# A change to a kernel

A Trainium2 kernel in Tile for eight cores. Each change is traced through the code before it is run; then its result is given, and at the end why.

## The inputs

From the reference program:

~~~python
kernel_name = 'mk_adaln_d1_jaxref_r4_478657'
~~~

The reference program's inputs, by name, type and shape, before any split over the cores:

~~~text
L0_attn_x: bfloat16 [8, 1024, 256]
L0_attn_W_in: bfloat16 [256, 512]
L0_attn_b_in: bfloat16 [512]
L0_attn_conv_w: bfloat16 [256, 1, 4]
L0_attn_conv_b: bfloat16 [256]
L0_attn_W_bc: bfloat16 [256, 32]
L0_attn_b_bc: bfloat16 [32]
L0_attn_W_dt: bfloat16 [256, 256]
L0_attn_b_dt: bfloat16 [256]
L0_attn_A_log: bfloat16 [256, 16]
L0_attn_D: bfloat16 [256]
L0_attn_W_out: bfloat16 [256, 256]
L0_attn_b_out: bfloat16 [256]
L0_attn_ln_g: bfloat16 [256]
L0_attn_ln_b: bfloat16 [256]
L0_ffn_ln_g: bfloat16 [256]
L0_ffn_ln_b: bfloat16 [256]
L0_ffn_aw1: bfloat16 [256, 1024]
L0_ffn_ab1: bfloat16 [1024]
L0_ffn_aw2: bfloat16 [1024, 256]
L0_ffn_ab2: bfloat16 [256]
L0_ffn_gate_w: bfloat16 [256, 6]
L0_ffn_gate_b: bfloat16 [6]
L0_ffn_ew1: bfloat16 [6, 256, 512]
L0_ffn_eb1: bfloat16 [6, 512]
L0_ffn_ew2: bfloat16 [6, 512, 256]
L0_ffn_eb2: bfloat16 [6, 256]
L0_ffn_gens: bfloat16 [4, 256, 256]
L0_ffn_gc_w: bfloat16 [512, 1]
L0_ffn_gc_b: bfloat16 [1]
L0_c: bfloat16 [8, 256]
L0_wmod: bfloat16 [256, 1536]
~~~

## The kernel

This version passes the check below. Parts that the changes do not touch are left out, as marked.

~~~python
import math
import concourse.bass as bass
import concourse.tile as tile
from concourse import masks, mybir
F32 = mybir.dt.float32
FH = mybir.dt.float16
BF = mybir.dt.bfloat16
A = mybir.AluOpType
AF = mybir.ActivationFunctionType
PSUM = bass.MemoryType.PSUM
CHUNKS = [256, 384, 256, 128]
LA = 2
GRP = 4
T = 1024
D = 256
E = 6
NS = 16
NG = 4
NQ = NS // NG
EPS = 1e-5
EXPM_SQ = 2
EXPM_Q = 6
# ... lines 23 to 28 left out
def kernel(tc, ins, outs):
    nc = tc.nc
    out = outs[0]
    I = {k[3:]: v for k, v in ins.items()}
    from contextlib import ExitStack
    with ExitStack() as es:
        const = es.enter_context(tc.tile_pool(name="const", bufs=1))
        work = es.enter_context(tc.tile_pool(name="work", bufs=1))
        ps = es.enter_context(tc.tile_pool(name="ps", bufs=1, space=PSUM))
        def ct(shape, dt, name):
            return const.tile(shape, dt, name=name)
        def row_bc(name, n, parts=128, eng=None):
            t = ct([parts, n], BF, "rb_" + name)
            src = I[name]
            ap = src[:] if len(src.shape) == 1 else src[:, :].rearrange("a b -> (a b)")
            (eng or nc.sync).dma_start(out=t[:], in_=ap[None, :].broadcast_to([parts, n]))
            return t
        def col(name, k, parts=128, eng=None):
            t = ct([parts, k], BF, "c_" + name)
            src = I[name]
            ap = src[:] if len(src.shape) == 1 else src[:, :].rearrange("a b -> (a b)")
            (eng or nc.sync).dma_start(out=t[:], in_=ap.rearrange("(k p) -> p k", p=parts))
            return t
        bounds = []
        t0 = 0
        for c in CHUNKS:
            bounds.append((t0, c))
            t0 += c
        assert t0 == T
        NC = len(CHUNKS)
# ... lines 59 to 102 stand in the diff
        nc.gpsimd.tensor_copy(idb[:], idf[:])
        ones = ct([1, 512], BF, "ones")
        nc.gpsimd.memset(ones[:], 1.0)
        ind5 = ct([5, 516], BF, "ind5")
        nc.gpsimd.memset(ind5[:], 1.0)
        nc.gpsimd.affine_select(
            out=ind5[:], in_=ind5[:], compare_op=A.is_ge, fill=0.0, base=-3, pattern=[[1, 516]], channel_multiplier=1
        )
        n1T = ct([128, 2, 4 + T], BF, "n1T")
        nc.gpsimd.memset(n1T[:, :, 0:4], 0.0)
        hlast = ct([128, 2, NQ, NG], BF, "hlast")
        def mm(shape, dt=F32, name="mm"):
            return ps.tile(shape, dt, name=name, tag="mm", bufs=2)
# ... lines 116 to 128 stand in the diff
                nc.vector.bn_aggr(mv[:, j], st[:, j])
# ... lines 130 to 135 stand in the diff
                nc.tensor.matmul(
                    modc[:, i : i + 1], wmod[:, k, i * 128 : (i + 1) * 128], sc[:, k : k + 1],
                    start=(k == 0), stop=(k == 1),
                )
        mc = ct([128, 4], F32, "mc")
        wk = work.tile([128, 4, 2, D], BF, name="wk", tag="wb", bufs=1)
        bias5 = ct([5, D], BF, "bias5")
        F0 = {}
        def front_ln(ci):
            t0, tn = bounds[ci]
            nt = tn // 128
            j0 = t0 // 128
            mv = stats([xt[:, j0 + j, :] for j in range(nt)], nt, "1")
            F0[ci] = (mv, rstd_of(mv, nt, "1"))
        def front_n1(ci):
            t0, tn = bounds[ci]
            nt = tn // 128
            j0 = t0 // 128
            mv, rs = F0[ci]
            n1 = w_([128, nt, D], BF, "n1")
            for j in range(nt):
                nc.vector.tensor_scalar(
                    n1[:, j], xt[:, j0 + j], mv[:, j, 0:1], rs[:, j : j + 1], A.subtract, A.mult
                )
            pt = mm([128, 2, tn], BF, name="ptr")
            for j in range(nt):
                for k in range(2):
                    nc.tensor.transpose(pt[:, k, j * 128 : (j + 1) * 128], n1[:, j, k * 128 : (k + 1) * 128], idb[:])
            F0[ci] = pt
        def front_h(ci):
            t0, tn = bounds[ci]
            pt = F0[ci]
            for k in range(2):
# ... lines 169 to 189 stand in the diff
            s = S[ci]
            p = mm([32, tn], name="pbc")
            for k in range(2):
                nc.tensor.matmul(p[:], w_bc[:, k], s["xc"][:, k], start=(k == 0), stop=(k == 1))
            bc = w_([32, tn], BF, "bc")
            nc.vector.tensor_scalar(bc[:], p[:], b_bc[:, 0:1], None, A.add)
            bcd = nc.dram_tensor(f"bcd{ci}", [32, tn], BF)
            nc.sync.dma_start(out=bcd[:, :], in_=bc[:])
            s["bcd"] = bcd
        def front_gate(ci):
            t0, tn = bounds[ci]
            s = S[ci]
            sg = ct([128, 2, tn], BF, f"sg{ci}")
            for cti in range(2):
                p = mm([128, tn], name="pgate")
                cs = slice(D + cti * 128, D + (cti + 1) * 128)
                nc.tensor.matmul(p[:], bin5[0:1, cs], ones[:, 0:tn], start=True, stop=False)
                for k in range(2):
# ... lines 208 to 219 stand in the diff
                    nc.tensor.matmul(
# ... lines 221 to 229 stand in the diff
        def bcload(gi):
            ci, nq, cti = U[gi]
            t0, tn = bounds[ci]
            b = w_([128, 2, NG, tn], BF, "BC", 3)
            for q in range(2):
                r0 = q * 16 + nq * NG
                nc.sync.dma_start(
                    out=b[:, q].rearrange("p n t -> p (n t)"),
                    in_=S[ci]["bcd"][r0 : r0 + NG, :]
                    .rearrange("n t -> (n t)")[None, :]
                    .broadcast_to([128, NG * tn]),
                )
            UD[gi]["BC"] = UD[gi + 1]["BC"] = b
        def exps(gi):
            ci, nq, cti = U[gi]
            t0, tn = bounds[ci]
            dA = w_([128, NG, tn + 2], FH, "dA", 2 * GRP)
            nc.vector.memset(dA[:, :, 0:2], 0.0)
            for n in range(NG):
# ... lines 249 to 268 stand in the diff
            h = w_([128, NG, tn + 2], BF, "h", 2)
            d = UD[gi]
            nc.vector.tensor_tensor_scan(
                h[:].rearrange("p n t -> p (n t)"),
                d["dA"][:].rearrange("p n t -> p (n t)"),
                d["uB"][:].rearrange("p n t -> p (n t)"),
                0.0,
                A.mult,
                A.add,
            )
            d["h"] = h
        def carry(gi):
            ci, nq, cti = U[gi]
            if ci + 1 < NC:
                nc.gpsimd.tensor_copy(hlast[:, cti, nq], UD[gi]["h"][:, :, CHUNKS[ci] + 1])
        def gmul(gi):
            d = UD[gi]
            nc.vector.tensor_tensor(d["uB"][:, :, 2:], d["h"][:, :, 2:], d["BC"][:, 1], A.mult)
        def ysum(gi):
            ci, nq, cti = U[gi]
            t0, tn = bounds[ci]
            s = S[ci]
            if nq == 0:
                p = ps.tile([128, tn], F32, name="py", tag="py", bufs=2)
                s.setdefault("py", []).append(p)
                nc.tensor.matmul(p[:], diagd[:, cti], s["xc"][:, cti], start=True, stop=False)
            p = s["py"][cti]
            for n in range(NG):
                nc.tensor.matmul(
                    p[:], idb[:], UD[gi]["uB"][:, n, 2:], start=False, stop=(nq == NQ - 1 and n == NG - 1)
# ... lines 299 to 301 left out
        def late_loads():
# ... lines 303 to 316 left out
            nc.sync.dma_start(out=W["eb1"][:], in_=I["ffn_eb1"][:, :].rearrange("e (k p) -> p (e k)", p=128))
            W["ab2"] = row_bc("ffn_ab2", D, parts=1)
            W["gcr"] = row_bc("ffn_gc_w", 2 * D)
            W["gcb"] = row_bc("ffn_gc_b", 1, parts=1)
            W["eb2"] = ct([E, D], BF, "eb2")
            nc.sync.dma_start(out=W["eb2"][:], in_=I["ffn_eb2"][:, :])
            W["aw2"] = ct([128, 8, D], BF, "aw2")
            nc.sync.dma_start(out=W["aw2"][:], in_=I["ffn_aw2"][:, :].rearrange("(k p) m -> p k m", p=128))
        def late_loads2():
            W["aw1"] = ct([128, 2, 4 * D], BF, "aw1")
            nc.sync.dma_start(out=W["aw1"][:], in_=I["ffn_aw1"][:, :].rearrange("(k p) m -> p k m", p=128))
            W["ew1"] = ct([128, E, 2, 512], BF, "ew1")
            W["ew2"] = ct([128, E, 4, D], BF, "ew2")
            for e in range(E):
                nc.sync.dma_start(
                    out=W["ew1"][:, e], in_=I["ffn_ew1"][e, :, :].rearrange("(k p) m -> p k m", p=128)
                )
        def late_loads3():
            for e in range(E):
                nc.sync.dma_start(
                    out=W["ew2"][:, e], in_=I["ffn_ew2"][e, :, :].rearrange("(k p) m -> p k m", p=128)
                )
        P = {}
        modr = ct([128, 6, D], BF, "modr")
        def prep_mod():
            screp = ct([128, 2, 128], BF, "screp")
            nc.vector.tensor_copy(screp[:], sc[:, :, None].broadcast_to([128, 2, 128]))
            for i in range(1, 3):
                p = mm([128, 512], name="modp")
                for k in range(2):
# ... lines 347 to 353 stand in the diff
            nc.vector.tensor_scalar(sgn[:], row, 0.0, 2.0, A.is_ge, A.mult)
            nc.vector.tensor_scalar(sgn[:], sgn[:], -1.0, None, A.add)
            nc.vector.tensor_tensor(pos[:], row, sgn[:], A.mult)
            nc.vector.tensor_scalar(pos[:], pos[:], 0.25, None, A.max)
            nc.vector.tensor_tensor(pos[:], pos[:], sgn[:], A.mult)
            return pos
        def prep_tail():
            ga = clampsign(modr[:, 2], "ga")
            gb = clampsign(modr[:, 5], "gb")
            gag = ct([128, D], BF, "gag")
            gab = ct([128, D], BF, "gab")
            nc.vector.tensor_tensor(gag[:], ga[:], W["alng"][:], A.mult)
            nc.vector.tensor_tensor(gab[:], ga[:], W["alnb"][:], A.mult)
            cb1 = ct([128, D], BF, "cb1")
            nc.vector.tensor_scalar(cb1[:], modr[:, 4], 1.0, None, A.add)
# ... lines 369 to 371 left out
            P.update(gag=gag, gab=gab, cb1=cb1, gb=gb, fl=fl)
        def prep_z(part):
# ... lines 374 to 378 left out
            for m in range(4 * part, 4 * part + 4):
                nc.vector.tensor_tensor_reduce(
                    junk[:], aw2[:, m], gcr[:, 0:D], 1.0, 0.0, A.mult, A.add, vz[:, m : m + 1]
# ... lines 382 to 387 left out
            nc.vector.tensor_tensor_reduce(junk[0:1, :], W["ab2"][:], gcr[0:1, 0:D], 1.0, 0.0, A.mult, A.add, zb[:])
            zbb = ct([1, 1], BF, "zbb")
            nc.vector.tensor_tensor(zbb[:], zb[:], W["gcb"][:], A.add)
            ab2g = ct([1, D], BF, "ab2g")
            nc.vector.tensor_tensor(ab2g[:], W["ab2"][:], P["gb"][0:1, :], A.mult)
            P.update(vzb=vzb, zbb=zbb, ab2g=ab2g)
        def prep_aw2(half):
            aw2 = W["aw2"]
            hs = slice(half * 2, half * 2 + 2)
            nc.gpsimd.tensor_tensor(aw2[:, hs], aw2[:, hs], P["gb"][:, None, :].broadcast_to([128, 2, D]), A.mult)
        def expm():
            exbuf = work.tile([128, 8, 2, D], F32, name="exbuf", tag="every", bufs=1)
            slots = dict(eB=0, eBT=1, eB2T=2, eX=3, eXT=6, eY0=1, eYT0=7)
            slots.update({f"eX{q}": 4 + q % 2 for q in range(EXPM_Q)})
            def xt_(name):
                return exbuf[:, slots[name]]
            B = xt_("eB")
            BT = xt_("eBT")
            nc.vector.tensor_scalar(B, gens[:], 1.0 / (1 << EXPM_SQ), None, A.mult)
            def transp(dst, src):
                p = mm([128, 2, D], name="ptr32")
                for i in range(2):
                    for k in range(2):
# ... lines 411 to 417 stand in the diff
                    for k in range(2):
                        nc.tensor.matmul(
                            p[:, i], lT[:, k, i * 128 : (i + 1) * 128], r[:, k], start=(k == 0),
                            stop=(k == 1 and diag is None),
                        )
                    if diag is not None:
                        nc.tensor.matmul(
                            p[:, i, i * 128 : (i + 1) * 128], idf[:], diag, start=False, stop=True
                        )
                return p
# ... lines 428 to 442 stand in the diff
            yield
            for q in range(EXPM_Q - 2, -1, -1):
                p = prod(B2T, X, diag=cIs[q])
                X2 = xt_(f"eX{q}")
                nc.vector.scalar_tensor_tensor(X2, B, cf[2 * q + 1], p[:], A.mult, A.add)
                X = X2
                yield
# ... lines 450 to 452 left out
            for sidx in range(EXPM_SQ):
# ... lines 454 to 461 left out
                nc.scalar.copy(Y, prod(XT, X)[:])
                yield
                nc.scalar.copy(YT, prod(X, XT)[:])
                X, XT = Y, YT
                yield
            ev = work.tile([128, 8, 4 * D], BF, name="ev", tag="every", bufs=1)
            mine = send_[:].rearrange("p a b -> p (a b)")
            with tc.collective(replica_groups=[list(range(8))], shared_outs=[ev[:]], sems=1) as cc:
                (recv,) = cc.sems
                inc = cc.remote_dma_broadcast_einops(ev[:], mine, remote_sem=recv, repeat="R p f -> S p R f")
# ... lines 472 to 496 left out
        def ln_steps(ci):
            t0, tn = bounds[ci]
# ... lines 499 to 506 left out
                    nc.vector.tensor_tensor(y2[:, cti], s["py"][cti][:], s["sg"][:, cti], A.mult)
# ... lines 508 to 570 left out
            def l6():
# ... lines 572 to 574 left out
                for k in range(2):
                    nc.vector.tensor_scalar(
                        n4T[:, k], s["pt"][:, k], fl[:, k : k + 1], fl[:, 2 + k : 3 + k], A.mult, A.add
                    )
                s.update(n4T=n4T, base=x1)
            def l7():
                h2, x1 = s["h2"], s["x1"]
                nc.gpsimd.tensor_tensor(h2[:], h2[:], bcx(P["gb"]), A.mult)
                nc.gpsimd.tensor_tensor(x1[:], h2[:], x1[:], A.add)
            return [l0, l1, l2, l3, l4, l5, l6, l7]
        def ffn_fns(ci):
            t0, tn = bounds[ci]
            nt = tn // 128
            s = S[ci]
            def logits():
                n4T = s["n4T"]
                pl = mm([128, nt, 8], name="pl")
                for j in range(nt):
                    nc.tensor.matmul(pl[:, j, 0:E], ones[:, 0:128], W["gate_b"][:], start=True, stop=False)
                    for k in range(2):
                        nc.tensor.matmul(
                            pl[:, j, 0:E], n4T[:, k, j * 128 : (j + 1) * 128], W["gate_w"][:, k], start=False,
                            stop=(k == 1),
                        )
                lg = w_([128, nt, 8], F32, "lg")
                nc.gpsimd.memset(lg[:], -1e30)
                s["pl"], s["lg"] = pl, lg
            def route1():
                lg, pl = s["lg"], s["pl"]
                nc.vector.tensor_copy(lg[:, :, 0:E], pl[:, :, 0:E])
# ... lines 605 to 627 stand in the diff
                for j in range(nt):
                    nc.tensor.transpose(pw[:, j * 128 : (j + 1) * 128], wtk[:, j], idb[:])
                s["pw"] = pw
            def route3():
                wT = w_([E, tn], BF, "wT", 2)
                nc.vector.tensor_copy(wT[:], s["pw"][:])
                wd = nc.dram_tensor(f"wd{ci}", [E, tn], BF)
                nc.sync.dma_start(out=wd[:, :], in_=wT[:])
                wb = w_([128, E, tn], BF, "wb")
                nc.sync.dma_start(
                    out=wb[:].rearrange("p n t -> p (n t)"),
                    in_=wd[:, :].rearrange("n t -> (n t)")[None, :].broadcast_to([128, E * tn]),
                )
                s.update(wT=wT, wb=wb)
            def abel(lo, hi):
                for m in range(lo, hi):
                    if m == 0:
                        s["ha"] = work.tile([128, 8, tn], BF, name="ha", tag="ha", bufs=2)
                    p = ps.tile([128, tn], F32, name="phid", tag="hid", bufs=2)
                    for k in range(2):
                        nc.tensor.matmul(
                            p[:], W["aw1"][:, k, m * 128 : (m + 1) * 128], s["n4T"][:, k], start=(k == 0),
                            stop=(k == 1),
                        )
                    nc.scalar.activation(s["ha"][:, m], p[:], AF.Gelu, bias=W["ab1"][:, m : m + 1])
            def hid(e):
                he = work.tile([128, 4, tn], BF, name="he", tag="he", bufs=3)
                s.setdefault("he", {})[e] = he
                for m in range(4):
                    p = ps.tile([128, tn], F32, name="phid", tag="hid", bufs=2)
                    for k in range(2):
                        nc.tensor.matmul(
                            p[:], W["ew1"][:, e, k, m * 128 : (m + 1) * 128], s["n4T"][:, k], start=(k == 0),
                            stop=(k == 1),
                        )
                    nc.scalar.activation(he[:, m], p[:], AF.Gelu, bias=W["eb1"][:, e * 4 + m : e * 4 + m + 1])
            def wmul(e, eng=None):
                he = s["he"][e]
                (eng or nc.vector).tensor_tensor(
                    he[:], he[:], s["wb"][:, e][:, None, :].broadcast_to([128, 4, tn]), A.mult
                )
            def second(e):
# ... lines 670 to 682 left out
            def fin_m():
                mT = w_([128, 2, tn], BF, "mT")
                for i in range(2):
                    nc.scalar.copy(mT[:, i], s["pm"][i][:])
                s["mT"] = mT
                s["ot"] = w_([128, nt, D], BF, "ot", 2)
                s["tz"] = w_([128, nt, 3], F32, "tz", 2)
                s["pa"] = {}
            def fin_a(j):
                mT = s["mT"]
                ha = s["ha"]
# ... lines 694 to 698 left out
                for m in range(8):
                    nc.tensor.matmul(pa[:, 0], ha[:, m, ts], W["aw2"][:, m], start=False, stop=(m == 7))
                    nc.tensor.matmul(pz[:], ha[:, m, ts], P["vzb"][:, m : m + 1], start=False, stop=False)
# ... lines 702 to 705 left out
                nc.scalar.activation(tz[:, j, 0:1], pz[:], AF.Tanh, scale=0.5)
                s["pa"][j] = pa
            def fin_b(j):
                tz = s["tz"]
                pa = s["pa"][j]
                nc.vector.tensor_scalar(tz[:, j, 1:2], tz[:, j, 0:1], 0.5, 0.5, A.mult, A.add)
                nc.vector.tensor_scalar(tz[:, j, 2:3], tz[:, j, 0:1], -0.5, 0.5, A.mult, A.add)
                tmp = w_([128, D], BF, "tmp", 2)
                nc.vector.scalar_tensor_tensor(tmp[:], pa[:, 0], tz[:, j, 2:3], s["base"][:, j], A.mult, A.add)
                nc.vector.scalar_tensor_tensor(s["ot"][:, j], pa[:, 1], tz[:, j, 1:2], tmp[:], A.mult, A.add)
            def send():
                every = w_([128, 8, nt * D], BF, "every")
                mine = s["ot"][:].rearrange("p a b -> p (a b)")
                with tc.collective(replica_groups=[list(range(8))], shared_outs=[every[:]], sems=1) as cc:
                    (recv,) = cc.sems
                    inc = cc.remote_dma_broadcast_einops(every[:], mine, remote_sem=recv, repeat="R p f -> S p R f")
                    cc.wait_inc(recv, inc, acquire=[every[:]])
                for r in range(8):
                    nc.sync.dma_start(
                        out=out[r, t0 : t0 + tn, :].rearrange("(j p) d -> p j d", p=128),
                        in_=every[:, r].rearrange("p (j d) -> p j d", j=nt),
                    )
            class Fns:
                pass
            f = Fns()
            f.logits, f.route1, f.route2, f.route3 = logits, route1, route2, route3
# ... lines 732 to 842 stand in the diff
~~~

## The check

Each version is built for the chip and then run in the instruction-level simulator with its race detector on. The run must end, and the outputs must be finite and agree with the reference within bounds. A version can fail by a data race, a semaphore race, a deadlock, NaN or inf, wrong values, a read of memory that it has not written, or a refusal by the build. The simulator fills memory that was never written with NaN and refuses most reads of bytes that still belong to an earlier tile. Tile gives a tile its slot at its first write; tiles of one tag take their slots in the order in which the code first writes them, while other ready work may be reordered; a deadlock over slots is found when the kernel is built.

## Change 1, to the kernel above

~~~diff
--- before.py
+++ after.py
@@ -59,44 +59,56 @@
         S = [dict() for _ in CHUNKS]
         nt0 = CHUNKS[0] // 128
         sched = es.enter_context(tc.manual_schedule())
-        ccol = ct([128, 2], BF, "ccol")
-        nc.sync.dma_start(out=ccol[:], in_=I["c"][0, :].rearrange("(k p) -> p k", p=128))
         xt = ct([128, 8, D], BF, "xt")
         xr = I["attn_x"][0, :, :].rearrange("(j p) d -> p j d", p=128)
         nc.sync.dma_start(out=xt[:, 0:nt0, :], in_=xr[:, 0:nt0, :])
-        wmod = work.tile([128, 2, 6 * D], BF, name="wmod", tag="ha", bufs=2)
-        wmr = I["wmod"][:, :].rearrange("(k p) m -> p k m", p=128)
-        nc.sync.dma_start(out=wmod[:, :, 0 : 2 * D], in_=wmr[:, :, 0 : 2 * D])
+        ccol = ct([128, 2], BF, "ccol")
+        nc.scalar.dma_start(out=ccol[:], in_=I["c"][0, :].rearrange("(k p) -> p k", p=128))
         w_in = work.tile([128, 2, 2 * D], BF, name="w_in", tag="h2", bufs=1)
-        nc.sync.dma_start(out=w_in[:], in_=I["attn_W_in"][:, :].rearrange("(k p) m -> p k m", p=128))
+        winr = I["attn_W_in"][:, :].rearrange("(k p) m -> p k m", p=128)
+        nc.sync.dma_start(out=w_in[:, :, 0:D], in_=winr[:, :, 0:D])
         cwb = work.tile([128, D, 4], BF, name="cwb", tag="he", bufs=3)
         nc.sync.dma_start(
             out=cwb[:].rearrange("p c k -> p (c k)"),
             in_=I["attn_conv_w"][:, :, :].rearrange("c o k -> (c o k)")[None, :].broadcast_to([128, 4 * D]),
         )
+        wmod = work.tile([128, 2, 6 * D], BF, name="wmod", tag="ha", bufs=2)
+        wmr = I["wmod"][:, :].rearrange("(k p) m -> p k m", p=128)
+        nc.sync.dma_start(out=wmod[:, :, 0 : 2 * D], in_=wmr[:, :, 0 : 2 * D])
+        a_log = ct([128, 2, NS], BF, "a_log")
+        nc.scalar.dma_start(out=a_log[:], in_=I["attn_A_log"][:, :].rearrange("(k p) n -> p k n", p=128))
         cw5 = ct([5, D], BF, "cw5")
         cb5 = ct([5, D], BF, "cb5")
         nc.vector.memset(cw5[:], 0.0)
         nc.vector.memset(cb5[:], 0.0)
         with nc.allow_non_contiguous_dma(reason="tiny transposed conv taps"):
-            nc.sync.dma_start(out=cw5[0:4, :], in_=I["attn_conv_w"][:, :, :].rearrange("c o k -> (o k) c"))
-        nc.sync.dma_start(out=cb5[4:5, :], in_=I["attn_conv_b"][:][None, :])
-        bin5 = row_bc("attn_b_in", 2 * D, parts=5)
+            nc.scalar.dma_start(out=cw5[0:4, :], in_=I["attn_conv_w"][:, :, :].rearrange("c o k -> (o k) c"))
+        nc.scalar.dma_start(out=cb5[4:5, :], in_=I["attn_conv_b"][:][None, :])
+        bin5 = row_bc("attn_b_in", 2 * D, parts=5, eng=nc.scalar)
         w_bc = ct([128, 2, 32], BF, "w_bc")
         nc.sync.dma_start(out=w_bc[:], in_=I["attn_W_bc"][:, :].rearrange("(k p) m -> p k m", p=128))
         b_bc = col("attn_b_bc", 1, parts=32)
         w_dt = ct([128, 2, D], BF, "w_dt")
         nc.sync.dma_start(out=w_dt[:], in_=I["attn_W_dt"][:, :].rearrange("(k p) m -> p k m", p=128))
         b_dt = col("attn_b_dt", 2)
-        a_log = ct([128, 2, NS], BF, "a_log")
-        nc.sync.dma_start(out=a_log[:], in_=I["attn_A_log"][:, :].rearrange("(k p) n -> p k n", p=128))
+        nc.sync.dma_start(out=xt[:, nt0:8, :], in_=xr[:, nt0:8, :])
+        nc.sync.dma_start(out=w_in[:, :, D:], in_=winr[:, :, D:])
         d_col = col("attn_D", 2)
-        nc.sync.dma_start(out=xt[:, nt0:8, :], in_=xr[:, nt0:8, :])
         gens = ct([128, 2, D], BF, "gens")
         epst = ct([128, 1], F32, "epst")
         nc.gpsimd.memset(epst[:], EPS)
         mhalf = ct([128, 1], F32, "mhalf")
         nc.gpsimd.memset(mhalf[:], -0.5)
+        mone = ct([128, 1], F32, "mone")
+        nc.gpsimd.memset(mone[:], -1.0)
+        ebase = ct([128, 1], F32, "ebase")
+        nc.gpsimd.memset(ebase[:], math.e)
+        wz = ct([128, 512], BF, "wz")
+        nc.vector.memset(wz[:], 0.0)
+        def warm(n):
+            p = ps.tile([128, 512], F32, name="warm", tag="moe0", bufs=1)
+            for i in range(n):
+                nc.tensor.matmul(p[:], wz[:, 0:128], wz[:], start=True, stop=True)
         idf = ct([128, 128], F32, "idf")
         masks.make_identity(nc, idf[:])
         idb = ct([128, 128], BF, "idb")
@@ -116,13 +128,13 @@
         def w_(shape, dt, name, bufs=1):
             return work.tile(shape, dt, name=name, tag=name, bufs=bufs)
         def rstd_of(mv, nt, name):
-            rs = w_([128, nt], F32, "rs_" + name)
+            rs = w_([128, nt], F32, "rs_" + name, 4 if name == "1" else 1)
             nc.gpsimd.tensor_tensor(rs[:], mv[:, :, 1], epst[:].broadcast_to([128, nt]), A.add)
             nc.gpsimd.tensor_tensor(rs[:], rs[:], mhalf[:].broadcast_to([128, nt]), A.pow)
             return rs
         def stats(src, nt, name):
             st = w_([128, nt, 6], F32, "st_" + name)
-            mv = w_([128, nt, 2], F32, "mv_" + name)
+            mv = w_([128, nt, 2], F32, "mv_" + name, 4 if name == "1" else 1)
             for j in range(nt):
                 nc.vector.bn_stats(st[:, j], src[j])
             for j in range(nt):
@@ -130,6 +142,11 @@
             return mv
         sc = ct([128, 2], BF, "sc")
         nc.scalar.activation(sc[:], ccol[:], AF.Silu)
+        an = ct([128, 2, NS], F32, "an")
+        nc.scalar.activation(an[:], a_log[:], AF.Exp)
+        sil = ct([128, 1], BF, "sil")
+        nc.scalar.activation(sil[:], sc[:, 0:1], AF.Silu)
+        warm(11)
         modc = mm([128, 4], name="modc")
         for i in range(4):
             for k in range(2):
@@ -169,21 +186,30 @@
                 nc.vector.tensor_scalar(
                     n1T[:, k, 4 + t0 : 4 + t0 + tn], pt[:, k], mc[:, 2 + k : 3 + k], mc[:, k : k + 1], A.mult, A.add
                 )
-        def front_conv(ci):
+        def front_conv_mm(ci, tags=(None, None)):
             t0, tn = bounds[ci]
             s = S[ci]
-            xc = ct([128, 2, tn], BF, f"xc{ci}")
+            s["pc"] = []
             for cti in range(2):
-                p = mm([128, tn], name="pconv")
+                if tags[cti] is None:
+                    p = mm([128, tn], name="pconv")
+                else:
+                    p = ps.tile([128, tn], F32, name="pconv", tag=tags[cti], bufs=2 if tags[cti] == "hid" else 1)
                 cs = slice(cti * 128, (cti + 1) * 128)
                 nc.tensor.matmul(p[:], bias5[:, cs], ind5[:, min(t0, 4) : min(t0, 4) + tn], start=True, stop=False)
-                for tap in range(4):
-                    for k in range(2):
+                for k in range(2):
+                    for tap in range(4):
                         o = 4 + t0 - 3 + tap
                         nc.tensor.matmul(
                             p[:], wk[:, tap, k, cs], n1T[:, k, o : o + tn], start=False, stop=(tap == 3 and k == 1)
                         )
-                nc.scalar.activation(xc[:, cti], p[:], AF.Silu)
+                s["pc"].append(p)
+        def front_silu(ci):
+            t0, tn = bounds[ci]
+            s = S[ci]
+            xc = ct([128, 2, tn], BF, f"xc{ci}")
+            for cti in range(2):
+                nc.scalar.activation(xc[:, cti], s["pc"][cti][:], AF.Silu)
             s["xc"] = xc
         def front_bc(ci):
             t0, tn = bounds[ci]
@@ -208,12 +234,11 @@
                     nc.tensor.matmul(p[:], w_in[:, k, cs], n1T[:, k, 4 + t0 : 4 + t0 + tn], start=False, stop=(k == 1))
                 nc.scalar.activation(sg[:, cti], p[:], AF.Silu)
             s["sg"] = sg
-        def front_dt(ci, ueng):
+        def front_dt(ci):
             t0, tn = bounds[ci]
             s = S[ci]
             xc = s["xc"]
             dt_ = ct([128, 2, tn], F32, f"dt{ci}")
-            u = ct([128, 2, tn], BF, f"u{ci}")
             for cti in range(2):
                 p = mm([128, tn], name="pdt")
                 for k in range(2):
@@ -221,9 +246,14 @@
                         p[:], w_dt[:, k, cti * 128 : (cti + 1) * 128], xc[:, k], start=(k == 0), stop=(k == 1)
                     )
                 nc.scalar.activation(dt_[:, cti], p[:], AF.Softplus, bias=b_dt[:, cti : cti + 1])
+            s["dt"] = dt_
+        def front_u(ci, ueng):
+            t0, tn = bounds[ci]
+            s = S[ci]
+            u = ct([128, 2, tn], BF, f"u{ci}")
             for cti in range(2):
-                ueng.tensor_tensor(u[:, cti], dt_[:, cti], xc[:, cti], A.mult)
-            s.update(dt=dt_, u=u)
+                ueng.tensor_tensor(u[:, cti], s["dt"][:, cti], s["xc"][:, cti], A.mult)
+            s["u"] = u
         U = [(ci, nq, cti) for ci in range(NC) for nq in range(NQ) for cti in range(2)]
         UD = [dict() for _ in U]
         NU = len(U)
@@ -249,20 +279,24 @@
                 nn = nq * NG + n
                 nc.scalar.activation(dA[:, n, 2:], S[ci]["dt"][:, cti], AF.Exp, scale=an[:, cti, nn : nn + 1])
             UD[gi]["dA"] = dA
-        def ubmul(gi, eng):
+        def ubmul(gi, eng, half=None):
             ci, nq, cti = U[gi]
             t0, tn = bounds[ci]
             BC = UD[gi]["BC"]
-            uB = w_([128, NG, tn + 2], BF, "uB", 4)
-            if ci == 0:
-                nc.gpsimd.memset(uB[:, :, 0:2], 0.0)
-            else:
-                nc.gpsimd.memset(uB[:, :, 0:1], 0.0)
-                nc.gpsimd.tensor_copy(uB[:, :, 1], hlast[:, cti, nq])
+            if half in (None, 0):
+                uB = w_([128, NG, tn + 2], BF, "uB", 4)
+                UD[gi]["uB"] = uB
+                if ci == 0:
+                    nc.gpsimd.memset(uB[:, :, 0:2], 0.0)
+                else:
+                    nc.gpsimd.memset(uB[:, :, 0:1], 0.0)
+                    nc.gpsimd.tensor_copy(uB[:, :, 1], hlast[:, cti, nq])
+            uB = UD[gi]["uB"]
+            ns = slice(0, NG) if half is None else slice(half * NG // 2, (half + 1) * NG // 2)
+            nn = NG if half is None else NG // 2
             eng.tensor_tensor(
-                uB[:, :, 2:], BC[:, 0], S[ci]["u"][:, cti][:, None, :].broadcast_to([128, NG, tn]), A.mult
+                uB[:, ns, 2:], BC[:, 0, ns], S[ci]["u"][:, cti][:, None, :].broadcast_to([128, nn, tn]), A.mult
             )
-            UD[gi]["uB"] = uB
         def scan(gi):
             ci, nq, cti = U[gi]
             t0, tn = bounds[ci]
@@ -347,7 +381,7 @@
                     nc.tensor.matmul(
                         p[:], screp[:, k], wmod[:, k, i * 512 : (i + 1) * 512], start=(k == 0), stop=(k == 1)
                     )
-                nc.scalar.copy(modr[:, 2 * i : 2 * i + 2, :].rearrange("p a b -> p (a b)"), p[:])
+                nc.vector.tensor_copy(modr[:, 2 * i : 2 * i + 2, :].rearrange("p a b -> p (a b)"), p[:])
         def clampsign(row, name):
             pos = ct([128, D], BF, name + "_p")
             sgn = w_([128, D], BF, "cl_s")
@@ -411,7 +445,7 @@
                         nc.tensor.transpose(
                             p[:, i, k * 128 : (k + 1) * 128], src[:, k, i * 128 : (i + 1) * 128], idf[:]
                         )
-                nc.scalar.copy(dst, p[:])
+                nc.vector.tensor_copy(dst, p[:])
             def prod(lT, r, diag=None):
                 p = mm([128, 2, D], name="pprod")
                 for i in range(2):
@@ -428,15 +462,16 @@
             transp(BT, B)
             yield
             B2T = xt_("eB2T")
-            nc.scalar.copy(B2T, prod(B, BT)[:])
+            nc.vector.tensor_copy(B2T, prod(B, BT)[:])
             cf = [1.0 / math.factorial(i) for i in range(2 * EXPM_Q)]
             X = xt_("eX")
             cIs = [exbuf[:, 7, i // 2, (i % 2) * 128 : (i % 2) * 128 + 128] for i in range(4)]
             cIs += [exbuf[:, 6, 0, 0:128], exbuf[:, 6, 0, 128:256]]
             top = cIs[5]
-            nc.scalar.mul(top, idf[:], cf[2 * EXPM_Q - 2])
+            cscale = lambda o, c: nc.gpsimd.tensor_scalar(o, idf[:], c, 1.0, A.mult, A.mult)
+            cscale(top, cf[2 * EXPM_Q - 2])
             for q in range(EXPM_Q - 1):
-                nc.scalar.mul(cIs[q], idf[:], cf[2 * q])
+                cscale(cIs[q], cf[2 * q])
             nc.vector.tensor_scalar(X, B, cf[2 * EXPM_Q - 1], None, A.mult)
             for i in range(2):
                 nc.vector.tensor_tensor(X[:, i, i * 128 : (i + 1) * 128], X[:, i, i * 128 : (i + 1) * 128], top, A.add)
@@ -605,23 +640,27 @@
                 mx = w_([128, nt, 8], F32, "mx")
                 for j in range(nt):
                     nc.vector.max(mx[:, j], lg[:, j])
-                df = w_([128, nt], F32, "df")
-                nc.vector.tensor_tensor(df[:], mx[:, :, 0], mx[:, :, 1], A.subtract)
-                th = w_([128, nt], F32, "th")
-                nc.scalar.activation(th[:], df[:], AF.Tanh, scale=0.5)
+                df = w_([128, nt, 4], F32, "df")
+                ex_, e1, p1, th = (df[:, :, i] for i in range(4))
+                bc1 = lambda c: c[:].broadcast_to([128, nt])
+                g = nc.gpsimd
+                g.tensor_tensor(e1, mx[:, :, 1], mx[:, :, 0], A.subtract)
+                g.tensor_tensor(ex_, bc1(ebase), e1, A.pow)
+                g.tensor_tensor(e1, ex_, bc1(mone), A.subtract)
+                g.tensor_tensor(p1, e1, bc1(mone), A.pow)
+                g.tensor_tensor(ex_, ex_, p1, A.mult)
+                g.tensor_tensor(th, p1, ex_, A.subtract)
                 w1 = w_([128, nt, E], F32, "w1")
                 w2 = w_([128, nt, E], F32, "w2")
                 b3 = lambda a: a[:, :, None].broadcast_to([128, nt, E])
                 nc.vector.tensor_tensor(w1[:], lg[:, :, 0:E], b3(mx[:, :, 0]), A.is_ge)
                 nc.vector.tensor_tensor(w2[:], lg[:, :, 0:E], b3(mx[:, :, 1]), A.is_ge)
-                s.update(th=th, w1=w1, w2=w2)
+                s.update(df=df, w1=w1, w2=w2)
             def route2():
-                th, w1, w2 = s["th"], s["w1"], s["w2"]
+                w1, w2 = s["w1"], s["w2"]
                 b3 = lambda a: a[:, :, None].broadcast_to([128, nt, E])
-                s2 = w_([128, nt], F32, "s2")
-                nc.vector.tensor_scalar(s2[:], th[:], -0.5, 0.5, A.mult, A.add)
-                nc.vector.tensor_tensor(w1[:], w1[:], b3(th), A.mult)
-                nc.vector.tensor_tensor(w2[:], w2[:], b3(s2), A.mult)
+                nc.vector.tensor_tensor(w1[:], w1[:], b3(s["df"][:, :, 3]), A.mult)
+                nc.vector.tensor_tensor(w2[:], w2[:], b3(s["df"][:, :, 0]), A.mult)
                 wtk = w_([128, nt, E], BF, "wtk")
                 nc.vector.tensor_tensor(wtk[:], w1[:], w2[:], A.add)
                 pw = mm([E, tn], BF, name="pw")
@@ -732,111 +771,178 @@
             f.abel, f.hid, f.wmul, f.second = abel, hid, wmul, second
             f.fin_m, f.fin_a, f.fin_b, f.send, f.nt = fin_m, fin_a, fin_b, send, nt
             return f
-        an = ct([128, 2, NS], F32, "an")
         diagd = ct([128, 2, 128], BF, "diagd")
-        front_ln(0)
-        for k in range(2):
-            nc.vector.tensor_tensor(
+        def wkmul(k, eng):
+            eng.tensor_tensor(
                 wk[:, :, k],
                 w_in[:, k, 0:D][:, None, :].broadcast_to([128, 4, D]),
                 cwb[:].rearrange("p c k -> p k c"),
                 A.mult,
             )
-            if k == 0:
-                front_n1(0)
+        front_ln(0)
+        wkmul(0, nc.vector)
+        wkmul(1, nc.gpsimd)
+        front_n1(0)
+        nc.vector.tensor_copy(mc[:, 0:2], modc[:, 0:2])
+        nc.vector.tensor_scalar(mc[:, 2:4], modc[:, 2:4], 1.0, None, A.add)
+        warm(2)
+        front_h(0)
         nc.vector.tensor_tensor(bias5[:], bin5[:, 0:D], cw5[:], A.mult)
         nc.vector.tensor_tensor(bias5[:], bias5[:], cb5[:], A.add)
-        nc.vector.tensor_copy(mc[:, 0:2], modc[:, 0:2])
-        nc.vector.tensor_scalar(mc[:, 2:4], modc[:, 2:4], 1.0, None, A.add)
-        front_h(0)
-        front_conv(0)
+        front_conv_mm(0)
+        front_silu(0)
+        nc.vector.tensor_scalar(an[:], an[:], -1.0, None, A.mult)
+        for c in range(1, NC):
+            front_ln(c)
         front_bc(0)
         bcload(0)
         bcload(2)
-        front_gate(0)
-        for k in range(2):
-            nc.gpsimd.tensor_tensor(diagd[:, k], idb[:], d_col[:, k : k + 1].broadcast_to([128, 128]), A.mult)
-        front_dt(0, nc.vector)
+        front_dt(0)
         late_loads()
-        nc.scalar.activation(an[:], a_log[:], AF.Exp)
-        nc.vector.tensor_scalar(an[:], an[:], -1.0, None, A.mult)
-        for gi in range(GRP):
+        front_n1(1)
+        front_u(0, nc.vector)
+        front_h(1)
+        front_conv_mm(1)
+        front_n1(2)
+        front_h(2)
+        front_conv_mm(2, ("hid", "hid"))
+        for gi in range(2 * GRP):
             exps(gi)
-        front_ln(1)
-        front_n1(1)
         ubmul(0, nc.vector)
         ubmul(1, nc.gpsimd)
         BG = {}
-        def at(slot, half, *fns):
-            BG.setdefault((slot, half), []).extend(fns)
-        at(0, 0, lambda: front_h(1), lambda: front_conv(1), late_loads2)
-        at(0, 1, lambda: front_ln(2))
-        at(1, 0, lambda: front_n1(2), lambda: front_bc(1))
-        at(1, 1, lambda: front_h(2), lambda: front_conv(2), lambda: front_ln(3))
-        at(2, 0, lambda: front_n1(3), lambda: front_bc(2))
-        at(2, 1, lambda: front_h(3), lambda: front_conv(3), lambda: front_bc(3))
-        at(2, 1, lambda: [front_gate(c) for c in range(1, NC)])
-        at(3, 0, lambda: [front_dt(c, nc.gpsimd if c > 1 else nc.vector) for c in range(1, NC)], late_loads3)
-        at(4, 0, prep_mod)
-        at(4, 1, prep_tail)
-        at(5, 0, lambda: prep_z(0))
-        at(5, 1, lambda: prep_z(1))
+        def at(slot, pos, *fns):
+            BG.setdefault((slot, pos), []).extend(fns)
+        at(0, 1, lambda: front_n1(3))
+        at(0, 2, lambda: front_h(3), lambda: front_conv_mm(3, ("moe0", "moe1")), late_loads2)
+        for k in range(2):
+            at(0, 2, lambda k=k: nc.gpsimd.tensor_tensor(
+                diagd[:, k], idb[:], d_col[:, k : k + 1].broadcast_to([128, 128]), A.mult))
+        at(1, 2, prep_mod)
+        at(2, 2, prep_tail)
+        at(3, 1, lambda: [front_silu(c) for c in range(1, NC)], late_loads3)
+        at(4, 1, lambda: front_bc(1), lambda: [front_gate(c) for c in range(2)])
+        at(4, 2, lambda: [front_gate(c) for c in range(2, NC)])
+        at(5, 1, lambda: [front_dt(c) for c in range(1, NC)])
+        at(5, 2, lambda: [front_bc(c) for c in range(2, NC)])
+        at(5, 2, lambda: front_u(1, nc.gpsimd))
+        at(6, 1, lambda: prep_z(0))
+        at(7, 1, lambda: prep_z(1))
+        at(7, 2, lambda: front_u(2, nc.gpsimd), lambda: front_u(3, nc.gpsimd))
         for i in range(4):
-            at(5 + i, 1, lambda i=i: prep_aw2(i))
+            at(9 + i, 2, lambda i=i: prep_aw2(i))
         ex = expm()
-        for i in range(24):
-            at(3 + i, 1, lambda: next(ex, None))
+        for slot in (1, 2, 3, 6, 7, 7, 8, 8, 10, 10, 11, 11, 12, 13, 13, 13, 14, 14, 15, 15, 15):
+            at(slot, 2, lambda: next(ex, None))
         FN = [ffn_fns(ci) for ci in range(NC)]
-        for ci in range(NC):
+        LS = [ln_steps(ci) for ci in range(NC)]
+        def lane(ci):
             b = 8 * (ci + 1)
             f = FN[ci]
-            L = ln_steps(ci)
-            at(b, 0, L[0], L[1])
+            L = LS[ci]
+            q = lambda fn, *a: (lambda: fn(*a))
+            at(b, 1, L[0], L[1])
             at(b + 1, 0, L[2])
-            at(b + 2, 0, L[3])
-            at(b + 3, 0, L[4])
-            at(b + 4, 0, L[5])
-            at(b + 4, 1, L[6], f.logits, L[7])
-            at(b + 5, 0, f.route1)
-            at(b + 5, 1, f.route2)
-            at(b + 6, 0, f.route3)
-            at(b + 6, 0, lambda f=f: f.abel(0, 4))
-            at(b + 6, 1, lambda f=f: f.abel(4, 8))
-            at(b + 7, 0, lambda f=f: f.hid(0))
-            at(b + 7, 1, lambda f=f: f.hid(1))
-            b += 8
-            at(b, 0, lambda f=f: (f.wmul(0), f.second(0)))
-            at(b, 1, lambda f=f: (f.wmul(1), f.second(1)))
-            at(b + 2, 0, lambda f=f: f.hid(2))
-            at(b + 2, 1, lambda f=f: f.hid(3))
-            at(b + 3, 0, lambda f=f: (f.wmul(2), f.hid(4)))
-            at(b + 3, 1, lambda f=f: (f.second(2), f.wmul(3), f.hid(5)))
-            at(b + 4, 0, lambda f=f: (f.wmul(4)))
-            at(b + 4, 1, lambda f=f: (f.second(3), f.wmul(5, nc.gpsimd)))
-            at(b + 5, 0, lambda f=f: (f.second(4)))
-            at(b + 5, 1, lambda f=f: (f.second(5), f.fin_m()))
-            for j in range(f.nt):
-                at(b + 6 + j // 2, j % 2, lambda f=f, j=j: f.fin_a(j))
-                at(b + 6 + (j + 1) // 2, (j + 1) % 2, lambda f=f, j=j: f.fin_b(j))
-            at(b + 8, 0, lambda f=f: f.send())
+            at(b + 1, 1, L[3])
+            at(b + 2, 0, L[4])
+            at(b + 2, 1, L[5])
+            at(b + 3, 0, L[6], f.logits)
+            at(b + 3, 1, f.route1, q(f.abel, 0, 4))
+            at(b + 3, 2, q(f.abel, 4, 8), L[7])
+            at(b + 4, 0, f.route2)
+            at(b + 4, 1, f.route3)
+            if ci + 2 < NC:
+                at(b + 6, 1, q(f.hid, 0))
+                at(b + 6, 2, q(f.hid, 1))
+                at(b + 7, 0, q(f.wmul, 0), q(f.second, 0), q(f.hid, 2))
+                at(b + 7, 1, q(f.wmul, 1), q(f.second, 1), q(f.hid, 3))
+                at(b + 8, 0, q(f.wmul, 2), q(f.second, 2))
+                at(b + 9, 0, q(f.wmul, 3), q(f.second, 3))
+                at(b + 10, 1, q(f.hid, 4))
+                at(b + 10, 2, q(f.hid, 5))
+                at(b + 11, 1, q(f.wmul, 4), q(f.second, 4))
+                at(b + 12, 0, q(f.wmul, 5), q(f.second, 5), f.fin_m)
+                pos = [(b + 12 + i // 3, i % 3) for i in range(1, 9)]
+                for j in range(f.nt):
+                    at(*pos[j], q(f.fin_a, j))
+                    at(*pos[j + 1], q(f.fin_b, j))
+                at(b + 15, 2, f.send)
+            else:
+                at(b + 4, 2, q(f.hid, 0))
+                at(b + 5, 1, q(f.hid, 1))
+                at(b + 6, 1, q(f.hid, 2))
+                at(b + 7, 0, q(f.wmul, 0), q(f.second, 0))
+        for ci in range(NC - 1):
+            lane(ci)
+        expsched = {6: range(8, 12)}
+        for gi in range(8, NU, 4):
+            expsched[gi] = range(gi + 4, min(gi + 8, NU))
+        def run(gi, pos):
+            for f in BG.pop((gi, pos), []):
+                f()
         for gi in range(NU):
-            if gi % GRP == 0:
-                for k in range(gi + GRP, min(gi + 2 * GRP, NU)):
-                    exps(k)
+            for k in expsched.get(gi, ()):
+                exps(k)
             if gi > 0:
                 carry(gi - 1)
                 ysum(gi - 1)
+            if gi + LA < NU:
+                ubmul(gi + LA, nc.gpsimd, 0)
+            run(gi, 0)
+            if gi + LA < NU:
+                ubmul(gi + LA, nc.gpsimd, 1)
+            scan(gi)
+            run(gi, 1)
             if gi + 4 < NU and gi % 2 == 0:
                 bcload(gi + 4)
-            if gi + LA < NU:
-                ubmul(gi + LA, nc.gpsimd)
-            scan(gi)
-            for f in BG.pop((gi, 0), []):
-                f()
             gmul(gi)
-            for f in BG.pop((gi, 1), []):
-                f()
+            run(gi, 2)
+        for key in sorted(BG):
+            run(*key)
+        f, L, p = FN[NC - 1], LS[NC - 1], FN[NC - 2]
         ysum(NU - 1)
-        for key in sorted(BG):
-            for f in BG[key]:
-                f()
+        L[0]()
+        L[1]()
+        p.wmul(1)
+        p.second(1)
+        p.hid(3)
+        L[2]()
+        p.wmul(2)
+        p.second(2)
+        p.hid(4)
+        L[3]()
+        p.wmul(3)
+        p.second(3)
+        p.hid(5)
+        L[4]()
+        p.wmul(4)
+        p.second(4)
+        L[5]()
+        p.wmul(5)
+        p.second(5)
+        p.fin_m()
+        L[6]()
+        f.logits()
+        f.abel(0, 4)
+        f.route1()
+        p.fin_a(0)
+        f.route2()
+        f.abel(4, 8)
+        p.fin_b(0)
+        f.route3()
+        L[7]()
+        for j in range(1, p.nt):
+            p.fin_a(j)
+            p.fin_b(j)
+        p.send()
+        for e in range(E):
+            f.hid(e)
+            f.wmul(e)
+            if e:
+                f.second(e - 1)
+        f.second(E - 1)
+        f.fin_m()
+        for j in range(f.nt):
+            f.fin_a(j)
+            f.fin_b(j)
+        f.send()
~~~

### Trace

1. Hunks in order.
 - Loads: `xt` first; `ccol`, `a_log`, `cw5`, `cb5`, `bin5` move to `nc.scalar`; `w_in` is loaded in two column halves; new constants `mone`, `ebase`, `wz`; `warm(n)` writes a PSUM tile of tag `moe0`.
 - `rs_1` and `mv_1` get 4 buffers.
 - `an` Exp moves early, dummy `sil`, `warm(11)`.
 - `front_conv` splits into `front_conv_mm` (tags mm, hid or moe0/moe1; k outside tap) and `front_silu`.
 - `front_dt` and `front_u` split. `ubmul` gets halves.
 - `prep_mod` and two of the expm copies move to vector; `cscale` moves to gpsimd.
 - Routing uses `pow` in `df[128, nt, 4]`.
 - The driver is rewritten: positions 0 to 2, `lane`, `expsched`, an explicit tail.

2. Loads. `w_in[:, :, 0:D]` and `w_in[:, :, D:]` cover all 512 columns. `wkmul` reads only 0:D, `front_gate` reads D onwards and comes at slot 4. `xt[:, 0:2]` and `xt[:, 2:8]` cover all 8. DMA from ACT is HWDGE, as the Trainium skill states, and none of these loads casts or accumulates. `wmod` columns 0:512 feed `modc`; the remaining columns for `prep_mod` are loaded in lines left out, as the diff does not touch them.

3. `warm`: `wz` is zeroed by vector before the matmul, 512 fp32 columns fill one 2 KiB bank. Nobody reads the tile. Does it block `moe0`? It has no accessor after its matmuls, so `warm(2)` and later `pconv` of chunk 3 get the slot afterwards. Closed.

4. Conv arithmetic. New order k = 0: taps 0..3, k = 1: taps 0..3; `stop=(tap == 3 and k == 1)` is still the last matmul, and the bias matmul has `start=True`. Chunk 1: t0 = 256, o = 257..260, reading columns from 257; columns up to 259 are from `front_h(0)`, the rest from `front_h(1)`, both before. Chunk 3: t0 = 896, last column 900 + 128 = 1028 = 4 + T, inside.

5. PSUM banks: mm 2, py 2, hid 2, moe0 1, moe1 1 make eight. The pending conv results are the delicate point. `front_conv_mm(1)` takes both mm slots, and their only readers are in `front_silu(1)`, written at `at(3, 1, ...)`. Before that the code writes `front_n1(2)`, whose `pt = mm(...)` is a third mm tile, then ptr of chunk 3, `prep_mod` and expm tiles. Can `pt` of chunk 2 ever get its slot?
   It needs the Silu of chunk 1 on ACT. That Silu needs only the chunk 1 conv matmuls, which precede the transposes on TensorE, and writes the const tile `xc1`.
   If every engine were held to code order there would be a ring: the Silu stands behind `exps(0..7)`; those stand behind the vector `memset(dA[:, :, 0:2])`, the first write of dA; that stands behind `front_h(2)`, which reads `pt`.
   By the stated rule, only first writes within one tag keep code order, and other ready work may be reordered. The dA memsets are ready at once (8 slots, 8 tiles), and so is the Silu; neither is a later first write of mm. The ring then opens: Silu 1, release of both mm slots, transposes of chunk 2. What `manual_schedule` adds to that rule is not printed. This stays the largest risk.

6. The mm order after that: ptr(2) read by `front_h(2)`, ptr(3) by `front_h(3)`, then `prep_mod` tiles, each copied at once. Pconv(2) fills both hid slots; the next hid tile is `abel` at slot 11, after Silu at slot 3. Pconv(3) sits in moe0/moe1; the next user is `second(0)` at slot 15. No ring there.

7. `ubmul` halves. half 0: slice(0, 2), half 1: slice(2, 4), nn = 2; `BC[:, 0, ns]` is [128, 2, tn], shapes agree. `uB` is made in half 0 and published at once. Carry columns are written in half 0. At gi = 6, ubmul(8) reads hlast[0, 0], written by carry(0) at gi = 1; carry(8) overwrites it at gi = 9. Four uB slots: ubmul(4) at gi = 2 needs uB(0) free, and `ysum(0)` stands at gi = 1. Fine.

8. Producers by name. ubmul(8) at gi = 6 needs `u` of chunk 1: (5, 2). bcload(8) at gi = 4 follows `run(4, 1)`, which makes bcd1. bcload(16) at gi = 12 follows (5, 2). exps(8..11) at gi = 6 follow dt at (5, 1). dA: gi = 6 reuses slots 0..3, already scanned; gi = 8 takes 12..15 after scans 4..7; gi = 28 gives an empty range. All 32 units are covered. `diagd` at (0, 2) precedes ysum(0) at gi = 1.

9. py: chunk 1's first tile is ysum(8) at gi = 9, after `L[0], L[1]` of lane 0 at (8, 1). Whether both py tiles are read there lies in left-out lines; the steps before were placed at the same slot.

10. Routing: e1 = m1 - m0, ex = e^e1, e1 = ex + 1, p1 = 1/(1 + ex), ex becomes p2, th = p1 - p2. Route2 uses df 3 (th) for the top mask and df 0 (p2) for the top-two mask: top gets p1, second gets p2. The old tanh(d/2) equals p1 - p2. All operands are SBUF fp32 on gpsimd, so its lack of a PSUM port is no matter. `df` lives until route2 of its own lane, before the next lane's route1.

11. Moved copies: `nc.vector.tensor_copy` from PSUM to SBUF has one input, legal. `cscale` computes idf*c*1.0 in SBUF on gpsimd. `an` is negated before the first `exps`.

12. Buffers: wb of lane ci + 1 is written at (b + 12, 1), the last wmul of lane ci is at (b + 12, 0). n4T of the next lane comes at (b + 11, 0), after `hid(5)` at (b + 10, 2). he, 3 slots: lane 2 takes hid 0, 1, 2 at 28 to 30 while lane 1's 4 and 5 are freed at 27 and 28. In the tail `p.hid(3)` comes after `p.second(0)` and `p.second(1)`. moe0/moe1: fin_m at 20, second(0) at 23; fin_m at 28, second(0) at 31. Clean.

13. expm gets 21 `next` calls instead of 24. About a dozen yields are visible or probable; the rest is left out. It ends at slot 15, before the first `send` at (23, 2) shares tag `every`. `prep_z` at 6 and 7 reads aw2 before `prep_aw2` at 9 to 12 scales it, and `fin_a` starts at 20.

14. Weighing: values, operands and producers all close. The riskiest access is the third mm tile behind pconv of chunk 1; it is closed by `nc.scalar.activation(xc[:, cti], s["pc"][cti][:], AF.Silu)`, ready work that may move ahead. The forecast is a pass, with a slot deadlock at build as the main alternative should the order be held strictly.

Verdict before the run: it passes the check (chance of passing: 62 in 100).

### Result

The version deadlocked.

~~~text
concourse.bass_interp.DeadlockException: Deadlock detected!
Tile ptr_366 (needed by I-367, InstMatmult from kernel.py::180) is waiting for a slot of tag 'mm' of pool 'ps' (bufs=2); all of that tag's slots are held by pconv_343, pconv_353.
Tile BC_541 (needed by I-542, InstDMACopy from kernel.py::266) is waiting for a slot of tag 'BC' (without tag= or offset=, a tile's tag is its name) of pool 'work' (bufs=3); all of that tag's slots are held by BC_280, BC_283, BC_458.
If the tiles on a line above must be live at the same time, raise bufs= for their tag or give some of them another tag.
Core 0, ins I-368, InstMatmult from kernel.py::180 deadlocked waiting for instruction I-367, InstMatmult from kernel.py::180 to start in instruction I-368
Core 0, ins I-369, InstMatmult from kernel.py::180 deadlocked waiting for instruction I-368, InstMatmult from kernel.py::180 to start in instruction I-369
Core 0, ins I-371, InstTensorScalarPtr from kernel.py::186 deadlocked waiting for instruction I-370, InstMatmult from kernel.py::180 to complete in instruction I-371
Core 0, ins I-371, InstTensorScalarPtr from kernel.py::186 deadlocked waiting for instruction I-367, InstMatmult from kernel.py::180 to complete in instruction I-371
Core 0, ins I-371, InstTensorScalarPtr from kernel.py::186 deadlocked waiting for instruction I-369, InstMatmult from /opt
~~~

## Trying a fix

Step 5 names this ring: ptr_366 is the chunk 2 transpose tile, pconv_343 and pconv_353 the two chunk 1 results, unread until at(3, 1). The held BC slots follow from the stalled vector queue. A repair must read both results before front_n1(2) in code order.

~~~diff
--- before.py
+++ after.py
@@ -804,4 +804,5 @@
         front_h(1)
         front_conv_mm(1)
+        front_silu(1)
         front_n1(2)
         front_h(2)
@@ -821,5 +822,5 @@
         at(1, 2, prep_mod)
         at(2, 2, prep_tail)
-        at(3, 1, lambda: [front_silu(c) for c in range(1, NC)], late_loads3)
+        at(3, 1, lambda: [front_silu(c) for c in range(2, NC)], late_loads3)
         at(4, 1, lambda: front_bc(1), lambda: [front_gate(c) for c in range(2)])
         at(4, 2, lambda: [front_gate(c) for c in range(2, NC)])
~~~

The Silu of chunk 1 now stands ahead of the exps on ACT and waits only for matmuls already issued, so both mm slots are free before the chunk 2 transposes. Chunks 2 and 3 keep their deferred Silu in hid, moe0 and moe1, whose next users come much later. No tile is added. What remains is a second fault hidden behind the first, chiefly in the left-out fin and expm lines or in the 21 next calls. Chance of passing: 80 in 100.

The patched version passed the check.

The pass confirms that reading chunk 1 earlier opens the ring; the patched version was not run on a chip. The patch cures the fault, but gives up chunk 1's share of the deferred Silu grouping. The cause's "must read both results before front_n1(2)" is too narrow: placing the pre-loop `exps` before `front_n1(2)` would, as far as the printed lines show, also open the ring. No run tested that.

## Why change 1 failed

The deciding rule is that under `tc.manual_schedule()` each engine keeps code order. No printed text states this rule, but the code names the mode, and both the failing run and the pass fit it: had the dA memsets moved ahead of `front_h(2)` on VectorE, or the chunk 1 Silu ahead of the waiting Exps, the ring would have opened. Before the change, `front_conv` read each result with a Silu before the next `mm` tile but one.

On a chip. The build stops while the instructions are being ordered, so no program exists and nothing reaches a chip.

The trace in hindsight. Step 5 went wrong. It wrote out the exact ring, then dissolved it with "The dA memsets are ready at once (8 slots, 8 tiles), and so is the Silu". That lets the builder move the memsets past `front_h(2)` and the Silu past the Exps, which the code order kept under `tc.manual_schedule()` does not allow. The line `sched = es.enter_context(tc.manual_schedule())` was noticed and left unresolved, although its name suggests that the author fixes the order.

Step 6 rests on the same release: its sequence of ptr(3) and `prep_mod` tiles starts only after ptr(2) gets a slot. Step 14 names the Silu line as the closure, yet that line is one link of the ring. The pass of the patched version showed no second fault.

To carry over. When a change delays the last reader of tiles, in PSUM or SBUF, that fill a tag's slots, in a kernel under `tc.manual_schedule()`, walk each engine in written order from the next tile of that tag to that reader. If the last readers of all the tiles that hold the slots stand behind work that needs the next tile, even through other engines, forecast a slot deadlock.
